# A change to a kernel

A Trainium2 kernel in Tile for eight cores. Each change is traced through the code before it is run; then its result is given, and at the end why.

## The inputs

From the reference program:

~~~python
kernel_name = 'mk_adaln_d1_jaxref_r8_d9799a'
~~~

The reference program's inputs, by name, type and shape, before any split over the cores:

~~~text
L0_attn_x: bfloat16 [8, 512, 128]
L0_attn_Wq: bfloat16 [128, 1024]
L0_attn_Wk: bfloat16 [128, 1024]
L0_attn_Wv: bfloat16 [128, 1024]
L0_attn_Wo: bfloat16 [1024, 128]
L0_attn_rel_emb: bfloat16 [32, 16]
L0_ffn_gate_w: bfloat16 [2, 128]
L0_ffn_w1: bfloat16 [2, 128, 512]
L0_ffn_b1: bfloat16 [2, 512]
L0_ffn_w2: bfloat16 [2, 512, 128]
L0_ffn_b2: bfloat16 [2, 128]
L0_ffn_sw1: bfloat16 [128, 512]
L0_ffn_sb1: bfloat16 [512]
L0_ffn_sw2: bfloat16 [512, 128]
L0_ffn_sb2: bfloat16 [128]
L0_c: bfloat16 [8, 128]
L0_wmod: bfloat16 [128, 768]
~~~

## The kernel

This version passes the check below.

~~~python
import numpy as np
import ml_dtypes
from concourse import mybir
import concourse.bass as bass
from concourse.kernels.custom_comms.mesh import tile_mesh_allgather_device
BF = mybir.dt.bfloat16
HF = mybir.dt.float16
F32 = mybir.dt.float32
AF = mybir.ActivationFunctionType
ALU = mybir.AluOpType
AX = mybir.AxisListType
BUCKET_STARTS = [0, 1, 2, 3, 4, 5, 6, 7, 8, 12, 16, 23, 32, 46, 64, 91]
ALPHA = 3.5
POOL_STEPS = (0, 1, 3, 5, 9, 11, 13)
SHARED_STEPS = (10, 12, 14, 15)
def input_shard_spec():
    b = ("core_a", "core_b", "hbm")
    return {"L0_attn_x": (b, None, None), "L0_c": (b, None)}
def _bucket(d):
    n = -d
    base = 16 if n < 0 else 0
    n = abs(n)
    return base + sum(1 for s in BUCKET_STARTS[1:] if n >= s)
def kernel(tc, ins, outs):
    nc = tc.nc
    x_d, c_d = ins["L0_attn_x"], ins["L0_c"]
    out_d = outs[0]
    groups = [list(range(8))]
    E = mybir.EngineType
    oh = np.zeros((32, 512 + 128), np.float32)
    for i in range(511):
        oh[_bucket(255 - i), i] += 1.0
        oh[15, i] -= 1.0
    oh[31, 512:] += 1.0
    oh[15, 512:] -= 1.0
    oh_d = nc.inline_tensor(oh.astype(ml_dtypes.bfloat16), name="oh_tab")
    eye = np.eye(128, dtype=np.float32)
    rev = np.kron(np.eye(2), np.eye(64)[::-1])
    idh_d = nc.inline_tensor(np.concatenate([eye, rev], 1).astype(np.float16), name="idh_tab")
    idb_d = nc.inline_tensor(eye.astype(ml_dtypes.bfloat16), name="idb_tab")
    with tc.sbuf_pool(name="const", bufs=1) as cp, tc.sbuf_pool(name="work", bufs=2) as wp, \
            tc.psum_pool(name="ps", bufs=1) as ps, tc.manual_schedule(engines={E.PE, E.Activation, E.DVE, E.Pool, E.SP}):
        def mm(out, lhsT, rhs, start, stop, **kw):
            return nc.tensor.matmul(out, lhsT, rhs, start=start, stop=stop, **kw)
        def misc(shape, dtype=F32):
            return ps.tile(shape, dtype, name="m", tag="m", bufs=4)
        def big(shape=(128, 1024), dtype=F32):
            return ps.tile(list(shape), dtype, name="S", tag="S", bufs=2, offset=0)
        def bank(i):
            return ps.tile([128, 2, 256], F32, name=f"B{i}", tag=f"B{i}", bufs=1, offset=2048 * i)
        x = cp.tile([128, 2, 2, 128], BF, name="x")
        ccol = cp.tile([128, 1], BF, name="ccol")
        idhr = cp.tile([128, 256], HF, name="idhr")
        idh = idhr[:, 0:128]
        wmod = cp.tile([128, 6, 128], BF, name="wmod")
        wk = cp.tile([128, 1024], BF, name="wk")
        wq = cp.tile([128, 1024], BF, name="wq")
        wv = cp.tile([128, 1024], BF, name="wv")
        idb = cp.tile([128, 128], BF, name="idb")
        rel = cp.tile([32, 16], BF, name="rel")
        oht = cp.tile([32, 640], BF, name="oht")
        rows = cp.tile([14, 128], BF, name="rows")
        nc.sync.dma_start(out=x[:], in_=x_d[0].rearrange("(h p b) d -> p h b d", p=128, b=2))
        nc.sync.dma_start(out=ccol[:], in_=c_d.rearrange("o d -> d o"))
        nc.gpsimd.dma_start(out=rel[:], in_=ins["L0_attn_rel_emb"][:, :])
        nc.gpsimd.dma_start(out=oht[:], in_=oh_d[:, :])
        wmod_d = ins["L0_wmod"].rearrange("k (s d) -> k s d", s=6)
        nc.sync.dma_start(out=wmod[:, 0:2, :], in_=wmod_d[:, 0:2, :])
        nc.sync.dma_start(out=idhr[:], in_=idh_d[:, :])
        nc.sync.dma_start(out=wk[:], in_=ins["L0_attn_Wk"][:, :])
        nc.sync.dma_start(out=wq[:], in_=ins["L0_attn_Wq"][:, :])
        nc.sync.dma_start(out=wv[:], in_=ins["L0_attn_Wv"][:, :])
        nc.sync.dma_start(out=wmod[:, 2:6, :], in_=wmod_d[:, 2:6, :])
        nc.sync.dma_start(out=idb[:], in_=idb_d[:, :])
        b1z = cp.tile([128, 1536], BF, name="b1z")
        wsrc = cp.tile([128, 512], BF, name="wsrc")
        nc.vector.memset(wsrc[:], 0.0)
        epsc = cp.tile([128, 1], F32, name="epsc")
        nc.vector.memset(epsc[:], 1e-5)
        tiny = cp.tile([128, 1], F32, name="tiny")
        nc.vector.memset(tiny[:], 1e-30)
        nc.scalar.preload_act_table_set("natural_log_exp_and_others")
        ones = cp.tile([128, 128], BF, name="ones")
        nc.gpsimd.memset(ones[:], 1.0)
        v = cp.tile([128, 4, 16, 65], HF, name="v")
        nc.gpsimd.memset(v[:, :, :, 64:65], 1.0)
        nc.gpsimd.memset(b1z[:], 0.0)
        nc.gpsimd.dma_start(out=b1z[0:1, 0:1024], in_=ins["L0_ffn_b1"].rearrange("(o e) h -> o (e h)", o=1))
        nc.gpsimd.dma_start(out=b1z[0:1, 1024:1536], in_=ins["L0_ffn_sb1"].rearrange("(o h) -> o h", o=1))
        nc.gpsimd.dma_start(out=rows[0:8, :], in_=ins["L0_ffn_b1"].rearrange("e (c p) -> (e c) p", p=128))
        nc.gpsimd.dma_start(out=rows[8:12, :], in_=ins["L0_ffn_sb1"].rearrange("(c p) -> c p", p=128))
        nc.gpsimd.dma_start(out=rows[12:14, :], in_=ins["L0_ffn_gate_w"][:, :])
        ones2 = cp.tile([128, 256], BF, name="ones2")
        nc.gpsimd.memset(ones2[:], 1.0)
        wps_ = [big()]
        def warm(n, w=512):
            for _ in range(n):
                mm(wps_[0][:, 0:w], wsrc[:, 0:128], wsrc[:, 0:w], True, True)
        def ln_stats(blocks, tag):
            n = len(blocks)
            st = wp.tile([128, n, 6], F32, name="st" + tag)
            mv = wp.tile([128, n, 2], F32, name="mv" + tag)
            for i, b in enumerate(blocks):
                nc.vector.bn_stats(st[:, i, :], b)
            for i, b in enumerate(blocks):
                nc.vector.bn_aggr(mv[:, i, :], st[:, i, :])
            return mv
        def ln_rstd(mv, n, tag):
            lv = wp.tile([128, n, 1], F32, name="lv" + tag)
            nc.scalar.activation(lv[:], mv[:, :, 1:2], AF.Ln, bias=epsc[:])
            rs = wp.tile([128, n, 1], F32, name="rs" + tag)
            nc.scalar.activation(rs[:], lv[:], AF.Exp, scale=-0.5)
            return rs
        en = cp.tile([128, 1], F32, name="en")
        sg = cp.tile([128, 1], F32, name="sg")
        shl = cp.tile([128, 2], BF, name="shl")
        xn = cp.tile([128, 4, 128], HF, name="xn")
        modc = cp.tile([128, 2], F32, name="modc")
        modd = cp.tile([128, 2], F32, name="modd")
        ca1, sa, cb1, sb = (t[:, j:j + 1] for t in (modc, modd) for j in range(2))
        hT = cp.tile([128, 512], HF, name="hT")
        def xnorm(eng, h, b, mv, rs):
            eng.tensor_scalar(xn[:, 2 * h + b, :], x[:, h, b, :], mv[:, b, 0:1], rs[:, b, :], ALU.subtract, ALU.mult)
        hTr = cp.tile([128, 512], HF, name="hTr")
        hp_ = {}
        def hperm(h, rev):
            t = hp_[h, rev] = misc([128, 2, 128])
            for b in range(2):
                mm(t[:, b ^ rev, :], xn[:, 2 * h + b, :], idhr[:, rev * 128:rev * 128 + 128], True, True)
        def hmod(h, rev):
            dst = (hTr if rev else hT)[:, h * 256:(h + 1) * 256].rearrange("k (p b) -> k b p", b=2)
            if rev:
                nc.scalar.activation(dst, hp_[h, rev][:], AF.Identity, bias=sa, scale=ca1)
            else:
                nc.vector.tensor_scalar(dst, hp_[h, rev][:], ca1, sa, ALU.mult, ALU.add)
        sq = cp.tile([128, 2, 8, 8], F32, name="sq")
        sqr = cp.tile([128, 16], BF, name="sqr")
        def squares(i):
            w = (wk, wq)[i]
            nc.scalar.activation(sq[:, i], w[:].rearrange("k (p s f) -> k p s f", p=8, f=16)[:, :, :, 0], AF.Square)
        def modulation(t_p, sc, sh):
            for j, sl in enumerate((sc, sh)):
                for i in range(2):
                    mm(t_p[:, j:j + 1], wmod[:, sl, :], shl[:, i:i + 1], i == 0, i == 1)
        def modulation_copy(t, t_p):
            nc.vector.tensor_scalar(t[:, 0:1], t_p[:, 0:1], 1.0, None, ALU.add)
            nc.vector.tensor_copy(t[:, 1:2], t_p[:, 1:2])
        K = {}
        warm(6)
        modc_p = misc([128, 2])
        L_p = misc([16, 512])
        ss_p = misc([128, 32])
        nc.scalar.activation(en[:], ccol[:], AF.Exp, scale=-1.0)
        mv0 = ln_stats([x[:, 0, b, :] for b in range(2)], "1")
        nc.vector.tensor_scalar(en[:], en[:], 1.0, None, ALU.add)
        nc.vector.reciprocal(sg[:], en[:])
        nc.vector.tensor_tensor(shl[:, 0:1], sg[:], ccol[:], ALU.mult)
        nc.vector.scalar_tensor_tensor(shl[:, 1:2], ccol[:], sg[:], shl[:, 0:1], ALU.mult, ALU.subtract)
        rs0 = ln_rstd(mv0, 2, "1")
        mm(L_p[:, 0:511], rel[:], oht[:, 0:511], True, True)
        mm(ss_p[:, 16:32], oht[:, 512:640], rel[:], True, True)
        EL = cp.tile([16, 512], BF, name="EL")
        nc.scalar.activation(EL[:, 0:511], L_p[:, 0:511], AF.Exp)
        mv1 = ln_stats([x[:, 1, b, :] for b in range(2)], "1")
        rs1 = ln_rstd(mv1, 2, "1")
        squares(0)
        modulation(modc_p, 1, 0)
        warm(2)
        xnorm(nc.vector, 0, 0, mv0, rs0)
        xnorm(nc.vector, 0, 1, mv0, rs0)
        hperm(0, 1)
        hperm(0, 0)
        modulation_copy(modc, modc_p)
        xnorm(nc.vector, 1, 0, mv1, rs1)
        xnorm(nc.vector, 1, 1, mv1, rs1)
        warm(1)
        hmod(0, 1)
        hperm(1, 1)
        hperm(1, 0)
        hmod(0, 0)
        squares(1)
        hmod(1, 1)
        with nc.allow_low_precision(reason="a scale estimate only"):
            nc.vector.tensor_reduce(sqr[:].rearrange("k (a p) -> k a p", a=2), sq[:], AX.X, ALU.add)
        hmod(1, 0)
        L_dram = nc.dram_tensor("L_dram", [16, 512], BF)
        E_dram = nc.dram_tensor("E_dram", [16, 512], BF)
        TE = [cp.tile([128, 2, 346], BF, name=f"TE{p}") for p in range(8)]
        def load_T(p, src):
            nc.sync.dma_start(out=TE[p][:], in_=bass.AP(src, 2 * p * 512, [[1, 128], [512, 2], [1, 346]]))
        wo = cp.tile([128, 8, 128], BF, name="wo")
        w1 = cp.tile([128, 3, 512], BF, name="w1")
        w2 = cp.tile([128, 12, 128], BF, name="w2")
        b2 = cp.tile([1, 3, 128], BF, name="b2")
        QT = [[None, None] for _ in range(8)]
        KT = [None] * 8
        def proj_k(p, halves=None, pool=misc):
            if KT[p] is None:
                KT[p] = cp.tile([128, 512], HF, name=f"KT{p}")
            for c in (halves or [slice(0, 512)]):
                t = pool([128, 512])
                mm(t[:, c], wk[:, p * 128:(p + 1) * 128], hTr[:, c], True, True)
                nc.vector.tensor_copy(KT[p][:, c], t[:, c])
        def proj_q(p, hf, copy=None, pool=misc):
            t = pool([128, 256])
            mm(t[:], wq[:, p * 128:(p + 1) * 128], hT[:, hf * 256:hf * 256 + 256], True, True)
            QT[p][hf] = cp.tile([128, 256], HF, name=f"QT{p}_{hf}")
            (copy or nc.vector.tensor_copy)(QT[p][hf][:], t[:])
        def proj_v(b, i, copy=None):
            t = misc([128, 512])
            mm(t[:], hTr[:, b * 128:(b + 1) * 128], wv[:, i * 512:(i + 1) * 512], True, True)
            (copy or nc.vector.tensor_copy)(v[:, b, i * 8:(i + 1) * 8, 0:64], t[:].rearrange("k (h d) -> k h d", d=64))
        ed = cp.tile([128, 16, 1], F32, name="ed")
        vp = cp.tile([128, 2, 16, 65], HF, name="vp")
        R = cp.tile([128, 2, 8, 4], F32, name="R")
        nshift = cp.tile([128, 8], F32, name="nshift")
        BAND = [{}, {}]
        for hf in range(2):
            for kb in range(4):
                lo = max(hf * 256, (kb - 1) * 128)
                hi = min(hf * 256 + 256, kb * 128 + 218)
                if hi > lo:
                    BAND[hf][kb] = (lo - hf * 256, lo - kb * 128 + 128, hi - lo)
        ctxn = [cp.tile([128, 2, 1024], HF, name=f"ctxn{h}") for h in range(2)]
        NS = 16
        St, Pt = {}, {}
        def scores(s, j):
            hf, p = divmod(s, 8)
            S = St[s, j] = big()
            for i in range(2):
                kb = 2 * j + i
                for h in range(2):
                    r = slice(64 * h, 64 * h + 64)
                    mm(S[:, h * 512 + i * 256:h * 512 + i * 256 + 256], KT[p][r, kb * 128:(kb + 1) * 128], QT[p][hf][r, :],
                       i == 0, False, tile_position=(64 * h, 0), skip_group_check=True)
        def expo(s, j):
            P = Pt[s, j] = wp.tile([128, 2, 2, 256], BF, name="P", tag="P", bufs=12)
            nc.scalar.activation(P[:].rearrange("k a b q -> k (a b q)"), St.pop((s, j))[:], AF.Exp, bias=nshift[:, s % 8:s % 8 + 1])
        def mult(s, j):
            hf, p = divmod(s, 8)
            for i in range(2):
                if 2 * j + i in BAND[hf]:
                    q0, t0, w = BAND[hf][2 * j + i]
                    eng = nc.gpsimd if s in POOL_STEPS or (s in SHARED_STEPS and 2 * j + i == 3) else nc.vector
                    band = Pt[s, j][:, :, i, q0:q0 + w]
                    eng.tensor_tensor(band, band, TE[p][:, :, t0:t0 + w], ALU.mult)
        def ctx_sum(s, C, kbs, first):
            hf, p = divmod(s, 8)
            for n, kb in enumerate(kbs):
                for qb in range(2):
                    for h in range(2):
                        vt = vp[:, kb - 2] if (kb > 2 * hf + qb + 1) else v[:, kb]
                        mm(C[:, qb * 2 + h, :], Pt[s, kb // 2][:, h, kb % 2, qb * 128:(qb + 1) * 128], vt[:, 2 * p + h, :],
                           first and n == 0 and qb == 0 and h == 0, not first and n == 1, skip_group_check=True)
        def ctx(s):
            hf, p = divmod(s, 8)
            C = misc([128, 4, 65])
            for qb in range(2):
                for h in range(2):
                    for kb in range(4):
                        vt = vp[:, kb - 2] if (kb > 2 * hf + qb + 1) else v[:, kb]
                        mm(C[:, qb * 2 + h, :], Pt[s, kb // 2][:, h, kb % 2, qb * 128:(qb + 1) * 128], vt[:, 2 * p + h, :],
                           kb == 0, kb == 3)
            ctx_norm(s, C)
        def ctx_norm(s, C):
            hf, p = divmod(s, 8)
            del Pt[s, 0], Pt[s, 1]
            nc.vector.reciprocal(R[:, hf, p, :], C[:, :, 64])
            nc.vector.tensor_tensor(
                ctxn[hf][:, :, p * 128:(p + 1) * 128].rearrange("k q (h d) -> k q h d", h=2),
                C[:, :, 0:64].rearrange("k (q h) d -> k q h d", q=2),
                R[:, hf, p, :].rearrange("k (q h o) -> k q h o", q=2, o=1).to_broadcast([128, 2, 2, 64]), ALU.mult)
        def late_a():
            m_p = misc([128, 4])
            modulation(m_p[:, 0:2], 4, 3)
            modulation(m_p[:, 2:4], 2, 5)
            modulation_copy(modd, m_p[:, 0:2])
            lo, g = cp.tile([128, 2], F32, name="lo"), cp.tile([128, 2], F32, name="g")
            nc.vector.tensor_scalar(lo[:], m_p[:, 2:4], -0.25, None, ALU.min)
            nc.vector.scalar_tensor_tensor(g[:], m_p[:, 2:4], 0.25, lo[:], ALU.max, ALU.subtract)
            nc.vector.scalar_tensor_tensor(g[:], m_p[:, 2:4], 0.0, g[:], ALU.is_ge, ALU.mult)
            gh = cp.tile([128, 2, 2], BF, name="gh")
            nc.vector.tensor_tensor(g[:], g[:], lo[:], ALU.add)
            nc.vector.tensor_copy(gh[:, 0, :], g[:])
            nc.vector.tensor_tensor(gh[:, 1, :], g[:], gh[:, 0, :], ALU.subtract)
            gr = K["gr"] = cp.tile([128, 4, 128], BF, name="gr")
            nc.gpsimd.tensor_copy(gr[:], gh[:].rearrange("k t s -> k (t s)").unsqueeze(2).to_broadcast([128, 4, 128]))
            rT_p = misc([128, 14], BF)
            nc.tensor.transpose(rT_p[:], rows[:], idb[0:14, 0:14])
            rT = K["rT"] = cp.tile([128, 14], F32, name="rT")
            nc.vector.tensor_copy(rT[:], rT_p[:])
            ng = cp.tile([128, 1], F32, name="ng")
            g0r = K["g0r"] = cp.tile([128, 2, 128], BF, name="g0r")
            nc.gpsimd.tensor_copy(g0r[:, 0, :], rT[:, 12:13].to_broadcast([128, 128]))
            nc.gpsimd.tensor_scalar(ng[:], rT[:, 13:14], -1.0, None, ALU.mult)
            nc.gpsimd.tensor_copy(g0r[:, 1, :], ng[:].to_broadcast([128, 128]))
        def late_b():
            g_p = misc([128, 2, 128])
            for s in range(2):
                for t in range(2):
                    mm(g_p[:, s, :], K["gr"][:, 2 * t + s, :], idb[:], t == 0, t == 1)
            ga = K["ga"] = cp.tile([128, 256], F32, name="ga")
            nc.vector.tensor_copy(ga[:], g_p[:].rearrange("k a d -> k (a d)"))
        def late_c():
            ga = K["ga"]
            wos = K["wos"] = cp.tile([128, 8, 128], BF, name="wos")
            nc.gpsimd.tensor_tensor(wos[:], wo[:], ga[:, 0:128].unsqueeze(1).to_broadcast([128, 8, 128]), ALU.mult)
        def late_d():
            ga = K["ga"]
            w2s = K["w2s"] = cp.tile([128, 12, 128], BF, name="w2s")
            nc.gpsimd.tensor_tensor(w2s[:], w2[:], ga[:, 128:256].unsqueeze(1).to_broadcast([128, 12, 128]), ALU.mult)
        def late_e():
            bt = misc([128, 128])
            for e in range(3):
                mm(bt[:], ones[0:1, :], b2[:, e, :], e == 0, e == 2)
            b2r = K["b2r"] = cp.tile([128, 128], F32, name="b2r")
            nc.vector.tensor_tensor(b2r[:], bt[:], K["ga"][:, 128:256], ALU.mult)
        ctxT = [cp.tile([128, 8, 256], HF, name=f"ctxT{h}") for h in range(2)]
        W = [{}, {}]
        def tr(hf, p0, n, copy=None, pool=misc):
            tp = pool([128, n, 256], HF)
            for i in range(n):
                for qb in range(2):
                    nc.tensor.transpose(tp[:, i, qb * 128:(qb + 1) * 128],
                                        ctxn[hf][:, qb, (p0 + i) * 128:(p0 + i + 1) * 128], idh[:])
            (copy or nc.vector.tensor_copy)(ctxT[hf][:, p0:p0 + n, :], tp[:])
        def attn_out(hf, pairs=range(8)):
            w = W[hf]
            if 0 in pairs:
                w["o_p"] = misc([128, 2, 128])
            for p in pairs:
                for b in range(2):
                    mm(w["o_p"][:, b, :], ctxT[hf][:, p, b::2], K["wos"][:, p, :], p == 0 and b == 0, False, skip_group_check=True)
        def x1_stats(hf):
            w = W[hf]
            for b in range(2):
                mm(w["o_p"][:, b, :], idb[:], x[:, hf, b, :], False, True, skip_group_check=True)
            st = wp.tile([128, 2, 6], F32, name="st2", tag="st2")
            w["mv"] = wp.tile([128, 2, 2], F32, name="mv2", tag="mv2")
            for b in range(2):
                nc.vector.bn_stats(st[:, b, :], w["o_p"][:, b, :])
            for b in range(2):
                nc.vector.bn_aggr(w["mv"][:, b, :], st[:, b, :])
        def x1_keep(hf):
            w = W[hf]
            x1b = w["x1b"] = wp.tile([128, 258], F32, name="x1b", tag="x1b")
            nc.gpsimd.memset(x1b[:, 256:258], 0.0)
            nc.vector.tensor_tensor(x1b[:, 0:256].rearrange("k (b d) -> k b d", b=2), w["o_p"][:],
                                    K["b2r"][:].unsqueeze(1).to_broadcast([128, 2, 128]), ALU.add)
        def ln2_rstd(hf):
            W[hf]["rs"] = ln_rstd(W[hf]["mv"], 2, "2")
        def ln2_norm(hf):
            w = W[hf]
            w["n2"] = wp.tile([128, 2, 128], HF, name="n2", tag="n2")
            for b in range(2):
                nc.vector.tensor_scalar(w["n2"][:, b, :], w["o_p"][:, b, :], w["mv"][:, b, 0:1], w["rs"][:, b, :], ALU.subtract, ALU.mult)
        def ln2_mod(hf):
            w = W[hf]
            h2_p = misc([128, 256], HF)
            for b in range(2):
                nc.tensor.transpose(h2_p[:, b * 128:(b + 1) * 128], w["n2"][:, b, :], idh[:])
            h2 = w["h2"] = wp.tile([128, 256], HF, name="h2", tag="h2")
            nc.vector.tensor_scalar(h2[:], h2_p[:], cb1, sb, ALU.mult, ALU.add)
            w["hid"] = wp.tile([128, 12, 256], BF, name="hid", tag="hid")
        def gate(hf):
            w = W[hf]
            h2 = w["h2"]
            gd = misc([128, 256])
            for t in range(2):
                mm(gd[:], K["g0r"][:, t, :], h2[:], t == 0, t == 1)
            mk = w["mk"] = wp.tile([128, 2, 256], HF, name="mk", tag="mk")
            nc.vector.scalar_tensor_tensor(mk[:, 0, :], gd[:], 0.0, h2[:], ALU.is_ge, ALU.mult)
            nc.vector.tensor_tensor(mk[:, 1, :], h2[:], mk[:, 0, :], ALU.subtract)
        def hidden(hf, k, hp, eng, later=None):
            w = W[hf]
            e, ch = divmod(k, 4)
            rhs = w["h2"][:] if e == 2 else w["mk"][:, e, :]
            mm(hp, w1[:, e, ch * 128:(ch + 1) * 128], rhs, True, True)
            rT = K["rT"]
            def relu():
                if eng is nc.scalar:
                    nc.scalar.activation(w["hid"][:, k, :], hp, AF.Relu, bias=rT[:, k:k + 1])
                else:
                    nc.vector.tensor_scalar(w["hid"][:, k, :], hp, rT[:, k:k + 1], 0.0, ALU.add, ALU.max)
            if later is None:
                relu()
            else:
                later.append(relu)
        def hidden_bias(t, g):
            for i in range(2):
                k = ORDER[2 * g + i]
                mm(t[:, i, :], b1z[:, k * 128:(k + 1) * 128], ones2[:], i == 0, False, skip_group_check=True)
        def hidden_sum(hf, t, g):
            w = W[hf]
            for i in range(2):
                e, ch = divmod(ORDER[2 * g + i], 4)
                rhs = w["h2"][:] if e == 2 else w["mk"][:, e, :]
                mm(t[:, i, :], w1[:, e, ch * 128:(ch + 1) * 128], rhs, False, True, skip_group_check=True)
        def hidden_relu(hf, t, g, eng):
            k = ORDER[2 * g]
            o = W[hf]["hid"][:, k:k + 2, :]
            if eng is nc.scalar:
                nc.scalar.activation(o, t[:], AF.Relu)
            else:
                nc.vector.tensor_scalar(o, t[:], 0.0, None, ALU.max)
        ORDER = [8, 9, 10, 11, 0, 1, 2, 3, 4, 5, 6, 7]
        def down(hf, ks=range(12), pool=misc):
            w = W[hf]
            if 0 in ks:
                w["f_p"] = pool([128, 2, 128])
            for n in ks:
                for b in range(2):
                    mm(w["f_p"][:, b, :], w["hid"][:, ORDER[n], b * 128:(b + 1) * 128], K["w2s"][:, ORDER[n], :],
                       n == 0 and b == 0, n == 11, skip_group_check=True)
        def finish(hf):
            w = W[hf]
            w["fin"] = wp.tile([128, 258], BF, name="fin", tag="fin")
            nc.vector.tensor_tensor(w["fin"][:, 0:256], w["f_p"][:].rearrange("k b d -> k (b d)"), w["x1b"][:, 0:256], ALU.add)
            nc.gpsimd.tensor_copy(w["fin"][:, 256:258], ones[:, 0:2])
        def send(hf):
            n = 2 if hf else 1
            m = 128 // n
            pieces = [wp.tile([m, 8, 258], BF, name=f"every{n}{i}") for i in range(n)]
            with tc.collective(replica_groups=groups, shared_outs=[t[:] for t in pieces], sems=n) as cc:
                incs = [cc.remote_dma_broadcast_einops(t[:], W[hf]["fin"][i * m:(i + 1) * m, :], remote_sem=cc.sems[i], repeat="R p f -> S p R f")
                        for i, t in enumerate(pieces)]
                for i, t in enumerate(pieces):
                    cc.wait_inc(cc.sems[i], incs[i], acquire=[t[:]])
            for i, t in enumerate(pieces):
                t0 = hf * 256 + i * 2 * m
                nc.sync.dma_start(out=out_d[:, t0:t0 + 2 * m, :].rearrange("r (p b) d -> p r (b d)", b=2), in_=t[:, :, 0:256])
            return pieces[0]
        def check_rows():
            mx = wp.tile([128, 2], F32, name="mx")
            nc.vector.tensor_reduce(mx[:, 0:1], R[:], AX.XYZ, ALU.max)
            nc.vector.tensor_reduce(mx[:, 1:2], R[:], AX.XYZ, ALU.min)
            bad = wp.tile([128, 2], BF, name="bad")
            nc.gpsimd.tensor_scalar(bad[:, 0:1], mx[:, 0:1], 1e30, None, ALU.is_gt)
            nc.gpsimd.tensor_scalar(bad[:, 1:2], mx[:, 1:2], 1e-30, None, ALU.is_lt)
            K["bad"] = bad
        def exact_attention():
            l_p = misc([16, 512])
            mm(l_p[:, 0:511], rel[:], oht[:, 0:511], True, True)
            L = wp.tile([16, 512], BF, name="L")
            nc.vector.tensor_copy(L[:, 0:511], l_p[:, 0:511])
            nc.sync.dma_start(out=L_dram[:, 0:511], in_=L[:, 0:511])
            for p in range(8):
                load_T(p, L_dram)
            d_p = misc([128, 16])
            mm(d_p[:], oht[:, 512:640], rel[:], True, True)
            dl = wp.tile([128, 16], F32, name="dl")
            nc.vector.tensor_copy(dl[:], d_p[:])
            for h in range(16):
                p, r = h // 2, slice(64 * (h % 2), 64 * (h % 2) + 64)
                for q in range(4):
                    hf, qb = divmod(q, 2)
                    S = misc([128, 512])
                    band = [kb for kb in range(4) if abs(kb - q) <= 1]
                    mm(S[:], QT[p][hf][r, qb * 128:(qb + 1) * 128], KT[p][r, :], True, False, tile_position=(64 * (h % 2), 0), skip_group_check=True)
                    for kb in band:
                        t0 = (q - kb) * 128 + 128
                        w = min(128, 346 - t0)
                        mm(S[0:w, kb * 128:(kb + 1) * 128], TE[p][:, h % 2, t0:t0 + w], idb[:], False, kb == band[-1], skip_group_check=True)
                    sb = wp.tile([128, 512], F32, name="xs", tag="xs")
                    far = min(512, (q + 2) * 128)
                    nc.vector.tensor_copy(sb[:, 0:far], S[:, 0:far])
                    if far < 512:
                        nc.vector.tensor_scalar(sb[:, far:512], S[:, far:512], dl[:, h:h + 1], None, ALU.add)
                    m = wp.tile([128, 3], F32, name="xm", tag="xm")
                    nc.vector.tensor_reduce(m[:, 0:1], sb[:], AX.X, ALU.max)
                    nc.vector.tensor_scalar(m[:, 1:2], m[:, 0:1], -1.0, None, ALU.mult)
                    Pq = wp.tile([128, 512], HF, name="xp", tag="xp")
                    nc.scalar.activation(Pq[:], sb[:], AF.Exp, bias=m[:, 1:2])
                    Pt_p = misc([128, 4, 128], HF)
                    for kb in range(4):
                        nc.tensor.transpose(Pt_p[:, kb, :], Pq[:, kb * 128:(kb + 1) * 128], idh[:])
                    Pk = wp.tile([128, 4, 128], HF, name="xk", tag="xk")
                    nc.vector.tensor_copy(Pk[:], Pt_p[:])
                    C = misc([128, 65])
                    for kb in range(4):
                        mm(C[:], Pk[:, kb, :], v[:, kb, h, :], kb == 0, kb == 3)
                    nc.vector.reciprocal(m[:, 2:3], C[:, 64:65])
                    nc.vector.tensor_scalar(ctxn[hf][:, qb, h * 64:(h + 1) * 64], C[:, 0:64], m[:, 2:3], None, ALU.mult)
        def fallback(every):
            cnt = wp.tile([1, 1], F32, name="cnt")
            nc.vector.tensor_reduce(cnt[:], every[0:1, :, 256:258], AX.XYZ, ALU.add)
            cnti = wp.tile([1, 1], mybir.dt.int32, name="cnti")
            nc.vector.tensor_copy(cnti[:], cnt[:])
            rv = nc.values_load(cnti[:], min_val=0, max_val=4096)
            with tc.If(rv > 0):
                exact_attention()
                for hf in range(2):
                    tr(hf, 0, 4)
                    tr(hf, 4, 4)
                    attn_out(hf)
                    x1_stats(hf)
                    x1_keep(hf)
                    ln2_rstd(hf)
                    ln2_norm(hf)
                    ln2_mod(hf)
                    gate(hf)
                    for k in range(12):
                        hp = misc([128, 256])
                        hidden(hf, k, hp[:], nc.vector)
                    down(hf)
                    finish(hf)
                    send(hf)
        proj_k(0, [slice(0, 256)])
        proj_q(0, 0, nc.scalar.copy)
        mm(ss_p[:, 0:16], ones[:], sqr[:], True, True)
        prod = cp.tile([128, 8], F32, name="prod")
        nc.vector.tensor_copy(prod[:], ss_p[:, 0:8])
        nc.vector.tensor_tensor(prod[:], prod[:], ss_p[:, 8:16], ALU.mult)
        proj_k(0, [slice(256, 512)])
        nc.scalar.activation(prod[:], prod[:], AF.Ln, bias=tiny[:])
        nc.scalar.activation(prod[:], prod[:], AF.Exp, scale=0.5)
        nc.scalar.mul(nshift[:], prod[:], -ALPHA)
        scores(0, 0)
        scores(0, 1)
        expo(0, 0)
        nc.scalar.activation(ed[:, :, 0], ss_p[:, 16:32], AF.Exp)
        proj_q(1, 0)
        proj_k(1)
        proj_v(0, 0)
        nc.sync.dma_start(out=E_dram[:, 0:511], in_=EL[:, 0:511])
        load_T(0, E_dram)
        load_T(1, E_dram)
        for p in range(2, 8):
            load_T(p, E_dram)
        nc.sync.dma_start(out=wo[:], in_=ins["L0_attn_Wo"].rearrange("(c p) d -> p c d", p=128))
        nc.sync.dma_start(out=w1[:, 0:2, :], in_=ins["L0_ffn_w1"].rearrange("e d h -> d e h"))
        nc.sync.dma_start(out=w1[:, 2, :], in_=ins["L0_ffn_sw1"][:, :])
        nc.sync.dma_start(out=w2[:, 0:8, :], in_=ins["L0_ffn_w2"].rearrange("e (c p) d -> p (e c) d", p=128))
        nc.sync.dma_start(out=w2[:, 8:12, :], in_=ins["L0_ffn_sw2"].rearrange("(c p) d -> p c d", p=128))
        nc.sync.dma_start(out=b2[:, 0:2, :], in_=ins["L0_ffn_b2"].rearrange("(o e) d -> o e d", o=1))
        nc.sync.dma_start(out=b2[:, 2, :], in_=ins["L0_ffn_sb2"].rearrange("(o d) -> o d", o=1))
        def vprime(i):
            for kb in range(2):
                o = vp[:, kb, 8 * i:8 * i + 8]
                nc.gpsimd.tensor_tensor(o, v[:, 2 + kb, 8 * i:8 * i + 8], ed[:, 8 * i:8 * i + 8].to_broadcast([128, 8, 65]), ALU.mult)
        hA = list(ORDER)
        later = []
        def hid(eng=nc.vector):
            hp = misc([128, 256])
            hidden(0, hA.pop(0), hp[:], eng, later if eng is nc.scalar else None)
        K_, Q_, V_ = (lambda p: lambda: proj_k(p)), (lambda p, h: lambda: proj_q(p, h)), (lambda b, i: lambda: proj_v(b, i))
        QA = lambda p: lambda: proj_q(p, 0, nc.scalar.copy)
        def hid2(t):
            for i in range(2):
                hidden(0, hA.pop(0), t[:, i, :], nc.scalar, later)
        C_ = lambda s: lambda: ctx(s)
        call = lambda f, *a: lambda: f(*a)
        hidS = call(hid, nc.scalar)
        work = {
            0: [V_(1, 0)],
            1: [QA(2), K_(2)],
            2: [V_(2, 0), V_(3, 0), call(vprime, 0)],
            3: [Q_(3, 0), K_(3)],
            4: [late_a, V_(0, 1)],
            5: [QA(4), K_(4)],
            6: [V_(1, 1), V_(2, 1)],
            7: [Q_(5, 0), K_(5), C_(0)],
            8: [V_(3, 1), QA(6), late_b, C_(2)],
            9: [K_(6), C_(1)],
            10: [Q_(7, 0), K_(7)],
            11: [late_c, C_(3)],
            12: [Q_(0, 1), C_(4)],
            13: [late_d, late_e],
            14: [Q_(1, 1)],
            15: [C_(5)],
            16: [Q_(2, 1), C_(6)],
            17: [call(tr, 0, 0, 4)],
            18: [Q_(3, 1), C_(7)],
            19: [call(attn_out, 0, range(4))],
            20: [Q_(4, 1), call(tr, 0, 4, 4)],
            21: [C_(8)],
            22: [Q_(5, 1), call(attn_out, 0, range(4, 8)), call(x1_stats, 0), call(x1_keep, 0)],
            23: [C_(9), call(ln2_rstd, 0)],
            24: [call(ln2_norm, 0), Q_(6, 1), C_(10)],
            25: [call(ln2_mod, 0)],
            26: [Q_(7, 1), call(gate, 0), hid],
            27: [hid, C_(11)],
            28: [hid, C_(12)],
            29: [call(tr, 1, 0, 4), hid],
            30: [C_(13)],
            31: [lambda: hid2(bank(2)), C_(14)],
        }
        unit = lambda u: (u // 2, u % 2 ^ (u // 2 == NS - 1))
        for u in range(2 * NS):
            s, j = divmod(u, 2)
            if u and u + 1 < 2 * NS:
                scores(*unit(u + 1))
            if u:
                expo(*unit(u))
            while later:
                later.pop(0)()
            if s in POOL_STEPS and s != 1:
                mult(s, j)
            if (s, j) == (2, 0):
                mult(1, 0)
                mult(1, 1)
            if (s, j) == (4, 1):
                vprime(1)
            if u and (u - 1) // 2 not in POOL_STEPS:
                mult(*unit(u - 1))
            for f in work[u]:
                f()
        def flush():
            while later:
                later.pop(0)()
        flush()
        mult(*unit(2 * NS - 1))
        attn_out(1, range(4))
        down(0, range(4))
        C15 = misc([128, 4, 65])
        ctx_sum(NS - 1, C15, (2, 3), True)
        hid2(bank(3))
        tr(1, 4, 3, nc.scalar.copy)
        flush()
        ctx_sum(NS - 1, C15, (0, 1), False)
        ctx_norm(NS - 1, C15)
        hid2(bank(0))
        flush()
        attn_out(1, [4, 5, 6])
        tr(1, 7, 1)
        hid2(bank(1))
        flush()
        attn_out(1, [7])
        x1_stats(1)
        ln2_rstd(1)
        down(0, range(4, 8))
        x1_keep(1)
        down(0, range(8, 12))
        ln2_norm(1)
        finish(0)
        send(0)
        tiles = [bank(i) for i in (2, 3, 0, 1)]
        for g in range(2):
            hidden_bias(tiles[g], g)
        ln2_mod(1)
        for g in (2, 3):
            hidden_bias(tiles[g], g)
        tiles += [misc([128, 2, 256]) for g in range(2)]
        hidden_bias(tiles[4], 4)
        gate(1)
        hidden_bias(tiles[5], 5)
        check_rows()
        f = [misc([128, 130]) for b in range(2)]
        def down1(g):
            for b in range(2) if g == 5 else [None]:
                for n in (2 * g, 2 * g + 1):
                    for c in range(2) if b is None else [b]:
                        mm(f[c][:, 0:128], W[1]["hid"][:, ORDER[n], c * 128:(c + 1) * 128], K["w2s"][:, ORDER[n], :],
                           n == 0, n == 11, skip_group_check=True)
        def step(g, eng):
            hidden_sum(1, tiles[g], g)
            hidden_relu(1, tiles[g], g, eng)
        step(0, nc.scalar)
        step(1, nc.scalar)
        step(2, nc.vector)
        step(3, nc.scalar)
        down1(0)
        step(4, nc.vector)
        step(5, nc.scalar)
        mm(f[1][:, 128:130], ones[:], K["bad"][:], False, True, skip_group_check=True)
        for g in range(1, 6):
            down1(g)
        fin = W[1]["fin"] = wp.tile([128, 258], BF, name="fin", tag="fin")
        nc.vector.tensor_tensor(fin[:, 0:128], f[0][:, 0:128], W[1]["x1b"][:, 0:128], ALU.add)
        nc.vector.tensor_tensor(fin[:, 128:258], f[1][:], W[1]["x1b"][:, 128:258], ALU.add)
        fallback(send(1))
~~~

## The check

Each version is built for the chip and then run in the instruction-level simulator with its race detector on. The run must end, and the outputs must be finite and agree with the reference within bounds. A version can fail by a data race, a semaphore race, a deadlock, NaN or inf, wrong values, a read of memory that it has not written, or a refusal by the build. The simulator fills memory that was never written with NaN and refuses most reads of bytes that still belong to an earlier tile. Tile gives a tile its slot at its first write; tiles of one tag take their slots in the order in which the code first writes them, while other ready work may be reordered; a deadlock over slots is found when the kernel is built.

## Change 1, to the kernel above

~~~diff
--- before.py
+++ after.py
@@ -124,17 +124,17 @@
         hTr = cp.tile([128, 512], HF, name="hTr")
         hp_ = {}
         def hperm(h, rev):
-            t = hp_[h, rev] = misc([128, 2, 128])
+            t = bank(2 + rev) if h else misc([128, 2, 128])
+            hp_[h, rev] = t[:, :, 0:128]
             for b in range(2):
-                mm(t[:, b ^ rev, :], xn[:, 2 * h + b, :], idhr[:, rev * 128:rev * 128 + 128], True, True)
+                mm(t[:, b ^ rev, 0:128], xn[:, 2 * h + b, :], idhr[:, rev * 128:rev * 128 + 128], True, True)
         def hmod(h, rev):
             dst = (hTr if rev else hT)[:, h * 256:(h + 1) * 256].rearrange("k (p b) -> k b p", b=2)
             if rev:
-                nc.scalar.activation(dst, hp_[h, rev][:], AF.Identity, bias=sa, scale=ca1)
+                nc.scalar.activation(dst, hp_[h, rev], AF.Identity, bias=sa, scale=ca1)
             else:
-                nc.vector.tensor_scalar(dst, hp_[h, rev][:], ca1, sa, ALU.mult, ALU.add)
-        sq = cp.tile([128, 2, 8, 8], F32, name="sq")
-        sqr = cp.tile([128, 16], BF, name="sqr")
+                nc.vector.tensor_scalar(dst, hp_[h, rev], ca1, sa, ALU.mult, ALU.add)
+        sq = cp.tile([128, 2, 8, 8], BF, name="sq")
         def squares(i):
             w = (wk, wq)[i]
             nc.scalar.activation(sq[:, i], w[:].rearrange("k (p s f) -> k p s f", p=8, f=16)[:, :, :, 0], AF.Square)
@@ -161,6 +161,8 @@
         mm(ss_p[:, 16:32], oht[:, 512:640], rel[:], True, True)
         EL = cp.tile([16, 512], BF, name="EL")
         nc.scalar.activation(EL[:, 0:511], L_p[:, 0:511], AF.Exp)
+        ed = cp.tile([128, 16, 1], F32, name="ed")
+        nc.scalar.activation(ed[:, :, 0], ss_p[:, 16:32], AF.Exp)
         mv1 = ln_stats([x[:, 1, b, :] for b in range(2)], "1")
         rs1 = ln_rstd(mv1, 2, "1")
         squares(0)
@@ -180,9 +182,6 @@
         hmod(0, 0)
         squares(1)
         hmod(1, 1)
-        with nc.allow_low_precision(reason="a scale estimate only"):
-            nc.vector.tensor_reduce(sqr[:].rearrange("k (a p) -> k a p", a=2), sq[:], AX.X, ALU.add)
-        hmod(1, 0)
         L_dram = nc.dram_tensor("L_dram", [16, 512], BF)
         E_dram = nc.dram_tensor("E_dram", [16, 512], BF)
         TE = [cp.tile([128, 2, 346], BF, name=f"TE{p}") for p in range(8)]
@@ -210,7 +209,6 @@
             t = misc([128, 512])
             mm(t[:], hTr[:, b * 128:(b + 1) * 128], wv[:, i * 512:(i + 1) * 512], True, True)
             (copy or nc.vector.tensor_copy)(v[:, b, i * 8:(i + 1) * 8, 0:64], t[:].rearrange("k (h d) -> k h d", d=64))
-        ed = cp.tile([128, 16, 1], F32, name="ed")
         vp = cp.tile([128, 2, 16, 65], HF, name="vp")
         R = cp.tile([128, 2, 8, 4], F32, name="R")
         nshift = cp.tile([128, 8], F32, name="nshift")
@@ -270,25 +268,33 @@
                 ctxn[hf][:, :, p * 128:(p + 1) * 128].rearrange("k q (h d) -> k q h d", h=2),
                 C[:, :, 0:64].rearrange("k (q h) d -> k q h d", q=2),
                 R[:, hf, p, :].rearrange("k (q h o) -> k q h o", q=2, o=1).to_broadcast([128, 2, 2, 64]), ALU.mult)
+        late = {}
         def late_a():
             m_p = misc([128, 4])
             modulation(m_p[:, 0:2], 4, 3)
             modulation(m_p[:, 2:4], 2, 5)
-            modulation_copy(modd, m_p[:, 0:2])
-            lo, g = cp.tile([128, 2], F32, name="lo"), cp.tile([128, 2], F32, name="g")
-            nc.vector.tensor_scalar(lo[:], m_p[:, 2:4], -0.25, None, ALU.min)
-            nc.vector.scalar_tensor_tensor(g[:], m_p[:, 2:4], 0.25, lo[:], ALU.max, ALU.subtract)
-            nc.vector.scalar_tensor_tensor(g[:], m_p[:, 2:4], 0.0, g[:], ALU.is_ge, ALU.mult)
-            gh = cp.tile([128, 2, 2], BF, name="gh")
-            nc.vector.tensor_tensor(g[:], g[:], lo[:], ALU.add)
-            nc.vector.tensor_copy(gh[:, 0, :], g[:])
-            nc.vector.tensor_tensor(gh[:, 1, :], g[:], gh[:, 0, :], ALU.subtract)
-            gr = K["gr"] = cp.tile([128, 4, 128], BF, name="gr")
-            nc.gpsimd.tensor_copy(gr[:], gh[:].rearrange("k t s -> k (t s)").unsqueeze(2).to_broadcast([128, 4, 128]))
+            mg = late["m"] = cp.tile([128, 4], F32, name="mg")
+            nc.vector.tensor_copy(mg[:], m_p[:])
             rT_p = misc([128, 14], BF)
             nc.tensor.transpose(rT_p[:], rows[:], idb[0:14, 0:14])
             rT = K["rT"] = cp.tile([128, 14], F32, name="rT")
             nc.vector.tensor_copy(rT[:], rT_p[:])
+        lo, g = cp.tile([128, 2], F32, name="lo"), cp.tile([128, 2], F32, name="g")
+        gh = cp.tile([128, 2, 2], BF, name="gh")
+        late_dve = [
+            lambda: nc.vector.tensor_scalar(lo[:], late["m"][:, 2:4], -0.25, None, ALU.min),
+            lambda: nc.vector.scalar_tensor_tensor(g[:], late["m"][:, 2:4], 0.25, lo[:], ALU.max, ALU.subtract),
+            lambda: nc.vector.scalar_tensor_tensor(g[:], late["m"][:, 2:4], 0.0, g[:], ALU.is_ge, ALU.mult),
+            lambda: nc.vector.tensor_tensor(g[:], g[:], lo[:], ALU.add),
+            lambda: nc.vector.tensor_copy(gh[:, 0, :], g[:]),
+            lambda: nc.vector.tensor_tensor(gh[:, 1, :], g[:], gh[:, 0, :], ALU.subtract),
+            lambda: modulation_copy(modd, late["m"][:, 0:2]),
+        ]
+        def late_g():
+            gr = K["gr"] = cp.tile([128, 4, 128], BF, name="gr")
+            nc.gpsimd.tensor_copy(gr[:], gh[:].rearrange("k t s -> k (t s)").unsqueeze(2).to_broadcast([128, 4, 128]))
+        def late_h():
+            rT = K["rT"]
             ng = cp.tile([128, 1], F32, name="ng")
             g0r = K["g0r"] = cp.tile([128, 2, 128], BF, name="g0r")
             nc.gpsimd.tensor_copy(g0r[:, 0, :], rT[:, 12:13].to_broadcast([128, 128]))
@@ -507,18 +513,19 @@
                     send(hf)
         proj_k(0, [slice(0, 256)])
         proj_q(0, 0, nc.scalar.copy)
-        mm(ss_p[:, 0:16], ones[:], sqr[:], True, True)
+        for i in range(8):
+            mm(ss_p[:, 0:16], ones[:], sq[:, :, :, i], i == 0, i == 7, skip_group_check=True)
         prod = cp.tile([128, 8], F32, name="prod")
         nc.vector.tensor_copy(prod[:], ss_p[:, 0:8])
         nc.vector.tensor_tensor(prod[:], prod[:], ss_p[:, 8:16], ALU.mult)
         proj_k(0, [slice(256, 512)])
+        hmod(1, 0)
         nc.scalar.activation(prod[:], prod[:], AF.Ln, bias=tiny[:])
         nc.scalar.activation(prod[:], prod[:], AF.Exp, scale=0.5)
         nc.scalar.mul(nshift[:], prod[:], -ALPHA)
         scores(0, 0)
         scores(0, 1)
         expo(0, 0)
-        nc.scalar.activation(ed[:, :, 0], ss_p[:, 16:32], AF.Exp)
         proj_q(1, 0)
         proj_k(1)
         proj_v(0, 0)
@@ -556,21 +563,21 @@
             1: [QA(2), K_(2)],
             2: [V_(2, 0), V_(3, 0), call(vprime, 0)],
             3: [Q_(3, 0), K_(3)],
-            4: [late_a, V_(0, 1)],
+            4: [call(mult, 1, 0), call(mult, 1, 1), V_(0, 1)],
             5: [QA(4), K_(4)],
-            6: [V_(1, 1), V_(2, 1)],
-            7: [Q_(5, 0), K_(5), C_(0)],
-            8: [V_(3, 1), QA(6), late_b, C_(2)],
-            9: [K_(6), C_(1)],
-            10: [Q_(7, 0), K_(7)],
-            11: [late_c, C_(3)],
-            12: [Q_(0, 1), C_(4)],
-            13: [late_d, late_e],
-            14: [Q_(1, 1)],
+            6: [V_(1, 1), late_a],
+            7: [QA(5), K_(5), C_(0)],
+            8: [V_(2, 1), C_(2)],
+            9: [QA(6), K_(6), C_(1)],
+            10: [V_(3, 1), call(vprime, 1), call(mult, 5, 0)],
+            11: [QA(7), K_(7), call(mult, 5, 1), late_g, C_(3)],
+            12: [Q_(0, 1), late_b],
+            13: [late_c, C_(4)],
+            14: [late_d, Q_(1, 1), late_e],
             15: [C_(5)],
             16: [Q_(2, 1), C_(6)],
             17: [call(tr, 0, 0, 4)],
-            18: [Q_(3, 1), C_(7)],
+            18: [Q_(3, 1), C_(7), late_h],
             19: [call(attn_out, 0, range(4))],
             20: [Q_(4, 1), call(tr, 0, 4, 4)],
             21: [C_(8)],
@@ -594,24 +601,22 @@
                 expo(*unit(u))
             while later:
                 later.pop(0)()
-            if s in POOL_STEPS and s != 1:
+            if s in POOL_STEPS and s not in (1, 5):
                 mult(s, j)
-            if (s, j) == (2, 0):
-                mult(1, 0)
-                mult(1, 1)
-            if (s, j) == (4, 1):
-                vprime(1)
             if u and (u - 1) // 2 not in POOL_STEPS:
                 mult(*unit(u - 1))
             for f in work[u]:
                 f()
+            if u > 6 and late_dve:
+                late_dve.pop(0)()
+                if u == 10:
+                    late_dve.pop(0)()
         def flush():
             while later:
                 later.pop(0)()
         flush()
         mult(*unit(2 * NS - 1))
         attn_out(1, range(4))
-        down(0, range(4))
         C15 = misc([128, 4, 65])
         ctx_sum(NS - 1, C15, (2, 3), True)
         hid2(bank(3))
@@ -619,12 +624,15 @@
         flush()
         ctx_sum(NS - 1, C15, (0, 1), False)
         ctx_norm(NS - 1, C15)
+        check_rows()
         hid2(bank(0))
         flush()
+        down(0, range(2))
         attn_out(1, [4, 5, 6])
         tr(1, 7, 1)
         hid2(bank(1))
         flush()
+        down(0, range(2, 4))
         attn_out(1, [7])
         x1_stats(1)
         ln2_rstd(1)
@@ -644,7 +652,6 @@
         hidden_bias(tiles[4], 4)
         gate(1)
         hidden_bias(tiles[5], 5)
-        check_rows()
         f = [misc([128, 130]) for b in range(2)]
         def down1(g):
             for b in range(2) if g == 5 else [None]:
~~~

### Trace

1. The diff, in order.
- `hperm`/`hmod`: half 1 moves from `misc` to `bank(3)` (rev) and `bank(2)`, PSUM bytes 6144 and 4096. These lie under tag S slot 1.
- `sq` becomes BF, and `sqr` and its reduce go. `ss_p[:, 0:16]` becomes eight accumulating matmuls.
- `ed` and its Exp move ahead of the second layer-norm statistics.
- `hmod(1, 0)` moves to after the second `proj_k(0)`.
- `late_a` is split into a PSUM copy `mg`, a list `late_dve` of seven Vector ops, `late_g` (`gr`) and `late_h` (`g0r`).
- `work` is rescheduled: V, Q, K_(7), `vprime(1)`, `mult(1,*)`, `mult(5,*)`, C_(4) and the late functions.
- The loop pops `late_dve` after `work[u]`.
- `down(0, range(4))` is split in two, and `check_rows` moves earlier.

2. Banks 2 and 3. `big` has two 4096-byte slots at offset 0, so slot 1 is bytes 4096-8191, exactly B2 and B3. Could a scores tile wait for a reader that is emitted after it? The readers are `hmod(1, 1)` on Scalar and `hmod(1, 0)` on Vector. Both are emitted before `scores(0, 0)`, so neither depends on scores. The `warm` calls touch only the slot of `wps_[0]`, whose last use `warm(1)` is emitted before `hperm(1, 1)`. If that tile sits in slot 0, it shares no bank with B2 or B3. The view `t[:, :, 0:128]` covers what the two matmuls write. Each matmul has start True; the Trainium skill's PSUM page says this clears bits, not data, so the first block survives the second. No cycle appears.

3. Readers of the moved `hmod(1, 0)`. It writes `hT[:, 256:512]`. The first reader is `Q_(0, 1)` at u=12. `proj_k(0, [slice(256, 512)])` reads `hTr`, written by `hmod(1, 1)`, which is still before it. Closed.

4. The `ss_p` sums. `sq` has dims (a, p, s). The old reduce ran over s, and the new loop takes `sq[:, :, :, i]` for i = 0..7, which also covers s. `ones` and `sq` are both BF. Each operand gives 2 x 8 = 16 columns at steps 64 and 8, a uniform step of 8, against 16 output columns. The start flag is set only at i=0, and no other group is opened in that bank between i=0 and i=7. Columns 16:32 get their bits cleared, but `ed` was read from them earlier in the code and the data is not cleared anyway. BF rounding only alters the shift, which cancels in the softmax. Whether the builder objects to a 3-D moving operand with a 2-D output is not in the printed lines; the element counts agree.

5. `ed`. Its source `mm(ss_p[:, 16:32], ...)` is emitted before it. The readers `vprime(0)` at u=2 and `vprime(1)` at u=10 come later. Closed by order of emission.

6. Projections against their readers. `scores(s, 0)` is emitted at u=2s-1.
- Pair 5: Q and K at u=7, scores at u=9.
- Pair 6: u=9, scores at u=11.
- Pair 7: u=11, scores at u=13.
- V half 1: blocks at u=4, 6, 8 and 10, with `V_(3, 1)` before `vprime(1)` in `work[10]`. The first ctx call on them, C_(4), is at u=13.

All hold.

7. `mult`. Step 1 at u=4 uses P tiles from `expo` at u=2 and u=3, and C_(1) is at u=9. For step 5, `mult(5, 0)` runs at u=10 after `expo(5, 0)` and `mult(5, 1)` runs at u=11, with C_(5) at u=15. The guard `s not in (1, 5)` prevents a double multiplication, and the second guard still skips both. P tiles live at u=12: numbers 0-7 have been released by C_(0), C_(2), C_(1) and C_(3), leaving 8-12, five of twelve slots. Closed.

8. The late chain, traced by u. `late_a` at u=6 writes `mg`. The body of the loop is `for f in work[u]: f()` and then `if u > 6 and late_dve: late_dve.pop(0)()`. The pops are:
- u=7: `lo` = min.
- u=8: `g` = max minus lo.
- u=9: `g` = is_ge times g.
- u=10: `g` + `lo`, then by `if u == 10` a second pop, `tensor_copy(gh[:, 0, :], g[:])`.
- u=11: `tensor_tensor(gh[:, 1, :], ...)`.
- u=12: `modulation_copy(modd, ...)`.

Where is `late_g`? `11: [QA(7), K_(7), call(mult, 5, 1), late_g, C_(3)]`. `work[11]` runs completely before the pop of u=11. So when `late_g` emits `nc.gpsimd.tensor_copy(gr[:], gh[:]...)`, only five of the seven ops have been emitted, and `gh[:, 1, :]` has no writer yet.

9. Could something else write `gh[:, 1, :]` earlier, or could scheduling repair it? `gh` is a fresh tile of the bufs=1 pool `cp`, and its only two writers are in `late_dve`. Dependencies follow the traced order, so the later subtract becomes a write after the read and must wait for the Pool copy. No schedule lets the copy see the value. The source `gh[:]` covers all four columns, so columns 2 and 3 are read unwritten. In the old code both writers preceded the copy in `late_a`.

10. Effect downstream. `gr[:, 2:4, :]` holds that content. `late_b` at u=12 sums `K["gr"][:, 2 * t + s, :]` for t=0 and 1 into `g_p`, then `ga`, which scales `wos`, `w2s` and `b2r`. With never-written memory filled with NaN, every output would be contaminated. The unwritten read comes first.

11. Remaining late parts. `modd` is written at u=12 and read by `ln2_mod(0)` at u=25. `late_h` at u=18 precedes `gate(0)` at u=26. `late_b` (12), `late_c` (13), `late_d` and `late_e` (14) are in order, and `wos` is needed at u=19. These close.

12. The tail. `down(0, range(2))` contains 0, so `f_p` is created there, and `range(2, 4)` reuses it. `misc` tiles alive around it: `o_p` of half 1, `f_p` and one `tr` tile, three of four. `check_rows` follows `ctx_norm(15)`, the last writer of `R`, and all of C_(0) to C_(14) are in `work`. Closed.

13. Weighing. The bank reuse and the 3-D moving operand leave only small doubts. The read of `gh[:, 1, :]` at u=11, one pop before its writer, is certain on every schedule. It is forecast to fail as a read of never-written memory; the alternative label is the NaN that the same read would deliver.

Verdict before the run: it reads memory that it has not written, or goes out of bounds (chance of passing: 4 in 100).

### Result

The version read memory that it had not written, or went out of bounds.

~~~text
concourse.bass_interp.WorkerFailure: Worker process crashed during simulation: 1 (exit code 1), 2 (exit code 1), 3 (exit code 1), 4 (exit code 1), 5 (exit code 1), 6 (exit code 1), 7 (exit code 1), 8 (exit code 1)
Worker 1 raised RuntimeError: Attempt to read data for sbuf tensor gh_246 (id: 62) accessed memory that's partially uninitialized
(The other workers' errors are in this exception's `raised`, and on stderr.)
~~~

## Trying a fix

Step 8 found this fault: `gh_246` in the message is the tile `gh`, whose columns `gh[:, 1, :]` `late_g` reads at u=11 before the sixth pop. The repair must emit six pops by u=10; a second pop at u=9 keeps `late_g` in place.

~~~diff
--- before.py
+++ after.py
@@ -610,5 +610,5 @@
             if u > 6 and late_dve:
                 late_dve.pop(0)()
-                if u == 10:
+                if u in (9, 10):
                     late_dve.pop(0)()
         def flush():
~~~

The pops become one at u=7, one at u=8, two at u=9 and two at u=10, so both halves of `gh` are written before `late_g` in `work[11]`. The seventh, `modulation_copy`, moves to u=11, long before `ln2_mod(0)` at u=25. `mg` exists since u=6, and no tile or slot is added. `lo` and `g` are rebound by no loop before the pops. What remains is a fault hidden behind this read, in the tail or the bank reuse. Chance of passing: 90 in 100.

The patched version passed the check.

The patched version passes in the simulator (it was not run on a chip), which confirms the cure: both halves of `gh` are written before `late_g`. The cause says "The repair must emit six pops by u=10". That holds only while `late_g` stays at u=11 and the drain stands after the work of the same trip; moving `late_g` to the front of `work[12]`, before `late_b`, is another place to mend, not run. The patch gives up only some spacing: u=9 takes a second Vector entry, and `modulation_copy` comes at u=11.

## Why change 1 failed

The deciding rule comes from the code and from how Tile tracks accesses: dependencies follow the traced order, so a write emitted after a read waits for it and cannot feed it. Before the change both writers of `gh` stood in `late_a`, ahead of the copy to `gr`. A chip would be harmed too (not run): `gr[:, 2:4, :]` would take whatever bytes `gh[:, 1, :]` held, and `late_b` adds them into `ga`.

The trace in hindsight. Step 8 decided it by counting pops against `late_g`, and step 9 excluded another writer. Step 1 says "a list `late_dve` of seven Vector ops": the list has seven entries but eight Vector instructions, since `modulation_copy` issues two; the pop count is unaffected. Step 6 says that `scores(s, 0)` is emitted at u=2s-1. That holds for steps 1 to 14 only: `scores(0, 0)` stands before the loop, and `unit` swaps the two halves of step 15, so `scores(15, 0)` comes at u=30. The pairs that step 6 lists are unaffected. Step 4 left open whether the builder takes `sq[:, :, :, i]` against a 2-D output. The failing run got past the build, and the patched version passes with that line. The same pass settles, for the simulator, the bank reuse of step 2 and the tail of step 12. The spread of NaN in step 10 was not run.

To carry over. When a straight block is split into a list drained a few entries per loop trip, count the entries emitted before each consumer, including whether the drain stands before or after the work of the same trip, and check that every slice the consumer reads is among them.
